# A change to a kernel

A Trainium2 kernel in raw Bass. Each change is traced through the code before it is run; then its result is given, and at the end why.

## The inputs

From the reference program:

~~~python
kernel_name = 'mk_macaron_d1_jaxref_r8_d34b66'
~~~

The reference program's inputs, by name, type and shape:

~~~text
L0_attn_hidden_states: float32 [1, 2048, 512]
L0_attn_Wq: float32 [4096, 512]
L0_attn_Wk: float32 [1024, 512]
L0_attn_Wv: float32 [1024, 512]
L0_attn_Wo: float32 [512, 4096]
L0_attn_Wg: float32 [4096, 512]
L0_attn_Win: float32 [32, 512]
L0_attn_dt_bias: float32 [32]
L0_attn_A_log_bias: float32 [32]
L0_attn_gnorm_w: float32 [128]
L0_ffn_router_weight: float32 [64, 512]
L0_ffn_router_bias: float32 [64]
L0_ffn_expert_bias: float32 [64, 512]
~~~

## The kernel

This version passes the check below. Parts that the changes do not touch are left out, as marked.

~~~python
from contextlib import ExitStack
import numpy as np
import concourse.bass as bass
from concourse import mybir
F32 = mybir.dt.float32
BF16 = mybir.dt.bfloat16
ALU = mybir.AluOpType
ACT = mybir.ActivationFunctionType
AX = mybir.AxisListType
P = 128
HID = 512
KT = HID // P
H, KVH = 32, 8
G = H // KVH
L = 2048
NCH = L // P
BLK = 4
TB = BLK * P
NB = L // TB
NE = 64
TOPK = 8
EPS = 1e-5
GW = G * P
NPIECE = 2 + 3 * G
PK, PQ, PV_, PG, PO = 0, 1, 1 + G, 2 + G, 2 + 2 * G
NFILL = 2 + 2 * G
FILLS = {0: {"A": 0, "B": 1, "C": 2}, 1: {"A": 3, "B": 4, "C": 5}, 2: {"A": 6, "B": 7}, 3: {"A": 8, "C": 9}}
EARLY = {10: (0, 1), 11: (3,), 12: (6,), 13: (8,)}
MID = {10: (2,), 11: (4, 5), 12: (7,), 13: (9,)}
FIRST = len(FILLS[0])
def steps(last):
    return range(1, NCH if last else NCH + 1)
def filled(n, last):
    return {} if last and n // BLK == NB - 1 else FILLS[n % BLK]
def ring_order(last):
    seq = []
    for n in steps(last):
        f = filled(n, last)
        seq += [("F", n // BLK, f[x]) for x in "ABC" if x in f] + [("W", n - 1)]
    if last:
        seq.append(("W", NCH - 1))
    order = {u: r for r, u in enumerate(seq)}
    order[("W", -1)] = -1
    return order
def turn_order(last):
    seq = []
    for n in steps(last):
        seq.append(("Z", n - 1))
        if n % BLK == 1 and filled(n, last):
            seq.append(("K", n // BLK))
    if last:
        seq.append(("Z", NCH - 1))
    return {u: r for r, u in enumerate(seq)}
def cs_event(n):
    return n - (n + 1) // NCH
def in_event(n):
    return n - n // NCH - 1
def build(nc, x, cos, sin, masks, wall, rwt, rb, eb2, wint, dtb, alog, gn, out):
    with ExitStack() as ctx:
        def sb(name, shape, dt=F32):
            return ctx.enter_context(nc.sbuf_tensor(name, shape, dt))
        class Sem:
            def __init__(self, name, per=0, before=0, free=0):
                self.sem = ctx.enter_context(nc.semaphore(name))
                self.per, self.base, self.free = per, before + free, free
            def at(self, g, idx):
                assert self.base + idx >= 0 or (isinstance(g, int) and g * self.per + self.base + idx >= 0), "waits are above zero"
                return g * self.per + (self.base + idx + 1)
        ACC = sb("ACC", [P, NCH, HID])
        XTH = sb("XTH", [P, KT, L], BF16)
        XTL = sb("XTL", [P, KT, L], BF16)
        COS = sb("COS", [P, L])
        SIN = sb("SIN", [P, L])
        WH = sb("WH", [P, NPIECE, HID], BF16)
        WL = sb("WL", [P, NPIECE, HID], BF16)
        STAGE = sb("STAGE", [P, 2, HID])
        EG = sb("EG", [P, NCH * H])
        WJ = sb("WJ", [P, NCH * H])
        DT = sb("DT", [P, NCH * H])
        DCH = sb("DCH", [P, NCH * H])
        GH = sb("GH", [P, NCH * H], BF16)
        GL = sb("GL", [P, NCH * H], BF16)
        IDF = sb("IDF", [P, P])
        MB = sb("MB", [P, 3, P], BF16)
        DM = sb("DM", [P, G, P])
        HALF = sb("HALF", [P, G])
        EPSC = sb("EPSC", [P, G])
        GNH = sb("GNH", [P, 1])
        RWT = sb("RWT", [P, KT, NE])
        RB = sb("RB", [P, NE])
        EBH = sb("EBH", [P, HID], BF16)
        EBL = sb("EBL", [P, HID], BF16)
        BANK = [ctx.enter_context(nc.psum_tensor(f"B{i}", [P, 512], F32)) for i in range(8)]
        RING = BANK[0:2]
        B_S, B_D, B_PV, B_IN, B_CS, B_T = BANK[2:8]
        def memory(stack, tensors):
            return [stack.enter_context(nc.sbuf_tensor(name, shape, dt)) for name, shape, dt in tensors]
        with ExitStack() as over:
            MASKS, ONES, DTB, ALOG, SPD, GF = memory(over, (
                ("MASKS", [P, 3, P], F32), ("ONES", [P, P], F32), ("DTB", [P, H], F32), ("ALOG", [P, H], F32),
                ("SPD", [P, 2, 7, BLK * H], F32), ("GF", [P, NCH * H], F32)))
        MH = sb("MH", [P, G, P], BF16)
        ML = sb("ML", [P, G, P], BF16)
        PF = sb("PF", [P, GW])
        PH = sb("PH", [P, 2, GW], BF16)
        PL = sb("PL", [P, 2, GW], BF16)
        WVF = sb("WVF", [P, G, P])
        WVH = sb("WVH", [P, GW], BF16)
        WVL = sb("WVL", [P, GW], BF16)
        YF = sb("YF", [P, GW])
        SQ = sb("SQ", [P, G, P])
        SS = sb("SS", [P, G])
        RM = sb("RM", [P, G])
        RR = sb("RR", [P, G])
        ZTH = sb("ZTH", [P, GW], BF16)
        ZTL = sb("ZTL", [P, GW], BF16)
        ST = sb("ST", [P, GW])
        STH = sb("STH", [P, GW], BF16)
        STL = sb("STL", [P, GW], BF16)
# ... lines 120 to 131 left out
        QH = sb("QH", [P, 2, G, TB], BF16)
        QL = sb("QL", [P, 2, G, TB], BF16)
        KH = sb("KH", [P, 2, TB], BF16)
        KL = sb("KL", [P, 2, TB], BF16)
        KDH = sb("KDH", [P, 2, TB], BF16)
        KDL = sb("KDL", [P, 2, TB], BF16)
        VF = sb("VF", [P, 2, TB])
        VH = sb("VH", [P, 2, TB], BF16)
        VL = sb("VL", [P, 2, TB], BF16)
        G2 = sb("G2", [P, BLK + 1, GW])
        QS = sb("QS", [P, 2, TB])
        QF = sb("QF", [P, 2, TB])
        KF = sb("KF", [P, TB])
        TH = sb("TH", [P, GW])
        LTF, TRIF = MASKS[:, 0, :], MASKS[:, 1, :]
        LTB, TRIB, IDB = MB[:, 0, :], MB[:, 1, :], MB[:, 2, :]
# ... lines 148 to 179 left out
        sin_ready = Sem("sin_ready", NB * 5)
        ql_ready = Sem("ql_ready", NB * 2, free=2)
        m_ready = Sem("m_ready", NCH)
        dm_ready = Sem("dm_ready", NCH)
        wvf_ready = Sem("wvf_ready", NCH - 1, free=4)
        wvl_ready = Sem("wvl_ready", NCH - 1, free=1)
        pl_ready = Sem("pl_ready", NCH, free=1)
        rm_ready = Sem("rm_ready", NCH, free=1)
        rr_ready = Sem("rr_ready", NCH)
        wh_ready, wl_ready = Sem("wh_ready", PO), Sem("wl_ready", PO)
        woh_ready, wol_ready = Sem("woh_ready", G), Sem("wol_ready", G, free=2)
        w_landed = [Sem(f"w_landed{i}") for i in range(2)]
        f_bs, f_mv, f_ve, f_rstd, f_nmr = ([Sem(f"{n}{w}", 1) for w in range(2)] for n in (
            "f_bs", "f_mv", "f_ve", "f_rstd", "f_nmr"))
        f_xn = [Sem(f"f_xn{w}", 4) for w in range(2)]
        f_tp, f_xnt, f_lg, f_mx, f_mr, f_nm, f_ex = (Sem(n, k) for n, k in (
            ("f_tp", 4), ("f_xnt", 4), ("f_lg", 1), ("f_mx", 1), ("f_mr", 1), ("f_nm", 1), ("f_ex", 1)))
        f_gate, f_l = Sem("f_gate", 9), Sem("f_l", 1)
        f_wt, f_wtc, f_mix, f_ax, f_acc = (Sem(n, k) for n, k in (
# ... lines 199 to 202 left out
        d_series = Sem("d_series", 13)
        a_ready = Sem("a_ready")
        x_landed = [Sem(f"x_landed{i}") for i in range(NB)]
        c_landed = Sem("c_landed")
        rope_landed = Sem("rope_landed")
        out_sent = Sem("out_sent")
        const_pool, const_dve, const_act = Sem("const_pool"), Sem("const_dve"), Sem("const_act")
        attn_done = Sem("attn_done")
        block = ctx.enter_context(nc.Block())
        def mm3(out_, ah, al, bh, bl, first, last):
            nc.tensor.matmul(out_, ah, bh, start=first, stop=False)
            nc.tensor.matmul(out_, ah, bl, start=False, stop=False)
            return nc.tensor.matmul(out_, al, bh, start=False, stop=last)
        def bank(use):
            return RING[(use + NFILL + FIRST) % 2]
        def v_use(b):
            return ring_order(False)[("F", b - 1, PV_)] if b else PV_ - NFILL - FIRST
        def gate_use(b):
            return ring_order(False)[("F", b - 1, NFILL - 1)] if b else -1 - FIRST
        def k_use(b):
            return turn_order(False)[("K", b - 1)] if b else -1
        @block.sync
        def _(sp):
            for k in range(NB):
                sp.dma_start(ACC[:, k * BLK:(k + 1) * BLK, :], x[k]).then_inc(x_landed[k].sem, 16)
                if k == 0:
                    for dst, src in ((MASKS[:, :, :], masks), (IDF[:, :], masks[:, 2 * P:3 * P]), (RWT[:, :, :], rwt),
                                     (RB[:, :], rb), (EBF[:, :], eb2), (WINF[:, :, :], wint), (DTB[:, :], dtb),
                                     (ALOG[:, :], alog), (GN[:, :], gn)):
                        sp.dma_start(dst, src).then_inc(c_landed.sem, 16)
            sp.dma_start(COS[:, :], cos).then_inc(rope_landed.sem, 16)
            sp.dma_start(SIN[:, :], sin).then_inc(rope_landed.sem, 16)
            def load_weights(g):
                for i in range(NPIECE):
                    if 2 <= i < PO + 2:
                        sp.wait_ge(wl_ready.sem, wl_ready.at(g, i - 2))
                    else:
                        sp.wait_ge(wol_ready.sem, wol_ready.at(g, (i - 2 - PO) if i > PO else i - 2))
                    sp.dma_start(STAGE[:, i % 2, :], wall[g, i] if isinstance(g, int)
                                 else wall[bass.ds(g, 1), i].rearrange("a p n -> (a p) n")).then_inc(w_landed[i % 2].sem, 16)
            load_weights(0)
            with sp.Fori(1, KVH) as g:
                load_weights(g)
            for k in range(NB):
                sp.wait_ge(f_acc.sem, f_acc.at(NB + k, 3))
                sp.dma_start(out[k], ACC[:, k * BLK:(k + 1) * BLK, :]).then_inc(out_sent.sem, 16)
            sp.wait_ge(out_sent.sem, 16 * NB)
        def chunks_of(f):
            return ACC[:, f % NB * BLK:(f % NB + 1) * BLK, :]
        def dve_stats(dve, w, f):
# ... lines 253 to 258 left out
            A = chunks_of(f)
# ... lines 260 to 266 left out
        def pool_rstd(pool, w, f):
            pool.wait_ge(f_mv[w].sem, f_mv[w].at(f, 0))
            if f:
                pool.wait_ge(f_xn[w].sem, f_xn[w].at(f - 1, 3))
            nc.gpsimd.tensor_tensor(VE[:, w, :], MV[:, w, :, 1], EPSC[:, :], ALU.add)
            nc.gpsimd.tensor_scalar(NMR[:, w, :], MV[:, w, :, 0], -1.0, None, ALU.mult).then_inc(f_ve[w].sem, 1)
            pool.wait_ge(f_ve[w].sem, f_ve[w].at(f, 0))
            nc.gpsimd.tensor_tensor(RSTD[:, w, :], VE[:, w, :], HALF[:, 0:BLK], ALU.pow).then_inc(f_rstd[w].sem, 1)
            pool.wait_ge(f_rstd[w].sem, f_rstd[w].at(f, 0))
            nc.gpsimd.tensor_tensor(NMR[:, w, :], NMR[:, w, :], RSTD[:, w, :], ALU.mult).then_inc(f_nmr[w].sem, 1)
        def act_normalise(act, w, f):
            act.wait_ge(f_nmr[w].sem, f_nmr[w].at(f, 0))
            if w == 1:
                act.wait_ge(f_ax.sem, f_ax.at(f, 3))
            elif 2 <= f < NB + 2:
                act.wait_ge(f_tp2.sem, f_tp2.at(min(f - 2, NB - 1), 3))
            elif f >= NB + 2:
                act.wait_ge(f_ax.sem, f_ax.at(f - 2, 3))
            A = chunks_of(f)
            for i in range(BLK):
                nc.scalar.activation(XN[:, f % 2, i, :], A[:, i, :], ACT.Identity, bias=NMR[:, w, i:i + 1],
                                     scale=RSTD[:, w, i:i + 1]).then_inc(f_xn[w].sem, 1)
        def pe_turn(pe, f):
            for i in range(BLK):
                pe.wait_ge(f_xn[0].sem, f_xn[0].at(f, i))
                if 2 <= f < NB:
                    pe.wait_ge(f_xtl.sem, f_xtl.at(f - 2, i))
                elif f >= NB + 2:
                    pe.wait_ge(f_acc.sem, f_acc.at(f - 2, i))
                elif f % NB:
                    pe.wait_ge(f_xnt.sem, f_xnt.at(f - 1, i))
                for k in range(KT):
                    ins = nc.tensor.transpose(BANK[i][:, k * P:(k + 1) * P], XN[:, f % 2, i, k * P:(k + 1) * P], IDF[:, :])
                ins.then_inc(f_tp.sem, 1)
        def act_turned(act, f):
            for i in range(BLK):
                act.wait_ge(f_tp.sem, f_tp.at(f, i))
                nc.scalar.activation(XNT[:, i, :], BANK[i][:, :], ACT.Copy).then_inc(f_xnt.sem, 1)
        def pe_logits(pe, f):
            if f:
                pe.wait_ge(f_l.sem, f_l.at(f - 1, 0))
            for i in range(BLK):
                pe.wait_ge(f_xnt.sem, f_xnt.at(f, i))
                for k in range(KT):
                    ins = nc.tensor.matmul(BANK[4][:, i * NE:(i + 1) * NE], XNT[:, i, k * P:(k + 1) * P], RWT[:, k, :],
                                           start=(k == 0), stop=(k == KT - 1))
            ins.then_inc(f_lg.sem, 1)
        def dve_gate(dve, f):
# ... lines 315 to 343 left out
            dve.wait_ge(f_gate.sem, f_gate.at(f, 7))
            nc.vector.tensor_tensor(WHL[:, :, NE:2 * NE], WN[:, :, :], WHL[:, :, 0:NE], ALU.subtract).then_inc(f_gate.sem, 1)
        def act_exp(act, f):
            act.wait_ge(f_nm.sem, f_nm.at(f, 0))
            act.wait_ge(f_l.sem, f_l.at(f, 0))
            for i in range(BLK):
                ins = nc.scalar.activation(EX[:, i, :], LG[:, i, :], ACT.Exp, bias=NM[:, i:i + 1])
            ins.then_inc(f_ex.sem, 1)
        def pe_weights(pe, f):
            pe.wait_ge(f_gate.sem, f_gate.at(f, 8))
            WTP = BANK[5][:, 0:256].bitcast(BF16)
            for i in range(BLK):
                ins = nc.tensor.transpose(WTP[:, i * P:(i + 1) * P], WHL[:, i, :], IDB)
            ins.then_inc(f_wt.sem, 1)
        def act_weights(act, f):
            act.wait_ge(f_wt.sem, f_wt.at(f, 0))
            nc.scalar.activation(WT[:, :, :], BANK[5][:, 0:256].bitcast(BF16).rearrange("p (b t) -> p b t", b=BLK),
                                 ACT.Copy).then_inc(f_wtc.sem, 1)
        def pe_mix(pe, f):
            pe.wait_ge(f_wtc.sem, f_wtc.at(f, 0))
            for i in range(BLK):
                if (f + 1) % NB:
                    pe.wait_ge(f_xnt.sem, f_xnt.at(f + 1, i))
                nc.tensor.matmul(BANK[i][:, :], WT[:, i, :], EBH[:, :], start=True, stop=False)
                nc.tensor.matmul(BANK[i][:, :], WT[:, i, :], EBL[:, :], start=False, stop=True).then_inc(f_mix.sem, 1)
        def dve_add(dve, f):
            A = chunks_of(f)
            dve.wait_ge(f_xn[0].sem, f_xn[0].at(f, 3))
            for i in range(BLK):
                nc.vector.scalar_tensor_tensor(A[:, i, :], XN[:, f % 2, i, :], WS[:, i:i + 1], A[:, i, :],
                                               ALU.mult, ALU.add).then_inc(f_ax.sem, 1)
            for i in range(BLK):
                dve.wait_ge(f_ax.sem, f_ax.at(f, i))
                dve.wait_ge(f_mix.sem, f_mix.at(f, i))
                nc.vector.tensor_tensor(A[:, i, :], A[:, i, :], BANK[i][:, :], ALU.add).then_inc(f_acc.sem, 1)
        def pe_turn2(pe, f):
            for i in range(BLK):
                pe.wait_ge(f_xn[1].sem, f_xn[1].at(f, i))
                pe.wait_ge(f_acc.sem, f_acc.at(f, i))
                for k in range(KT):
                    ins = nc.tensor.transpose(BANK[i][:, k * P:(k + 1) * P], XN[:, f % 2, i, k * P:(k + 1) * P], IDF[:, :])
                ins.then_inc(f_tp2.sem, 1)
        def pe_dt(pe, f):
            for i in range(BLK):
                pe.wait_ge(f_xtl.sem, f_xtl.at(f, i))
                tok = f * TB + i * P
                for k in range(KT):
                    ins = mm3(BANK[6][:, (f * BLK + i) * H:(f * BLK + i + 1) * H],
                              XTH[:, k, tok:tok + P], XTL[:, k, tok:tok + P], WINH[:, k, :], WINL[:, k, :],
                              k == 0, k == KT - 1)
            ins.then_inc(d_dot.sem, 1)
        def act_turned2(act, f):
            for i in range(BLK):
                act.wait_ge(f_tp2.sem, f_tp2.at(f, i))
                nc.scalar.activation(XTH[:, :, f * TB + i * P:f * TB + (i + 1) * P],
                                     BANK[i][:, :].rearrange("p (k t) -> p k t", k=KT), ACT.Copy).then_inc(f_xth.sem, 1)
        def dve_turned2(dve, f):
            for i in range(BLK):
                dve.wait_ge(f_xth.sem, f_xth.at(f, i))
                tok = f * TB + i * P
                nc.vector.tensor_tensor(XTL[:, :, tok:tok + P], BANK[i][:, :].rearrange("p (k t) -> p k t", k=KT),
                                        XTH[:, :, tok:tok + P], ALU.subtract).then_inc(f_xtl.sem, 1)
        BH = BLK * H
        SPX, SPA, SPE, SP2, SPR, SPS, SPY = (SPD[:, :, i, :] for i in range(7))
        def by_head(T):
            return T[:, None, :].broadcast_to([P, BLK, H])
        def rows(ap):
            return ap.rearrange("p (c h) -> p c h", c=BLK)
        def dve_dt_in(dve, f):
            dve.wait_ge(d_dot.sem, d_dot.at(f, 0))
            nc.vector.tensor_tensor(rows(SPX[:, f % 2]), rows(BANK[6][:, f * BH:(f + 1) * BH]), by_head(DTB), ALU.add).then_inc(d_x.sem, 1)
            dve.wait_ge(d_x.sem, d_x.at(f, 0))
            nc.vector.scalar_tensor_tensor(SPA[:, f % 2], SPX[:, f % 2], -1.0, SPX[:, f % 2], ALU.mult, ALU.max).then_inc(d_abs.sem, 1)
        def act_dt_exp(act, f):
            act.wait_ge(d_abs.sem, d_abs.at(f, 0))
            nc.scalar.activation(SPE[:, f % 2], SPA[:, f % 2], ACT.Exp, scale=-1.0).then_inc(d_e.sem, 1)
# ... lines 420 to 443 left out
        def pool_dt(pool, f):
            cols = slice(f * BH, (f + 1) * BH)
            pool.wait_ge(d_g.sem, d_g.at(f, 0))
            nc.gpsimd.tensor_copy(GH[:, cols], GF[:, cols]).then_inc(d_gh.sem, 1)
            pool.wait_ge(d_gh.sem, d_gh.at(f, 0))
            nc.gpsimd.tensor_tensor(GL[:, cols], GF[:, cols], GH[:, cols], ALU.subtract).then_inc(d_gl.sem, 1)
        def pe_sums(pe, f):
            pe.wait_ge(d_g.sem, d_g.at(f, 0))
            if f:
                pe.wait_ge(d_exp.sem, d_exp.at(f - 1, 0))
            for j, lhs in enumerate((TRIF, LTF, ONES[:, :])):
                ins = nc.tensor.matmul(B_T[:, j * BH:(j + 1) * BH], lhs, GF[:, f * BH:(f + 1) * BH], start=True, stop=True)
            ins.then_inc(d_cum.sem, 1)
        def act_sums(act, f):
            act.wait_ge(d_cum.sem, d_cum.at(f, 0))
            for j, dst in enumerate((EG, WJ, DCH)):
                ins = nc.scalar.activation(dst[:, f * BH:(f + 1) * BH], B_T[:, j * BH:(j + 1) * BH], ACT.Exp)
            ins.then_inc(d_exp.sem, 1)
        def pool_wj(pool, f):
            cols = slice(f * BH, (f + 1) * BH)
            pool.wait_ge(d_exp.sem, d_exp.at(f, 0))
            nc.gpsimd.tensor_tensor(WJ[:, cols], WJ[:, cols], DT[:, cols], ALU.mult).then_inc(d_wj.sem, 1)
        @block.tensor
        def _(pe):
# ... lines 468 to 473 left out
            for k in range(NB):
# ... lines 475 to 483 left out
                pe_dt(pe, k)
            def wkt(piece, k):
                return WH[:, piece, k * P:(k + 1) * P], WL[:, piece, k * P:(k + 1) * P]
            def fill(g, b, item, use, fresh, gw):
                out_bank = bank(use)
                pe.wait_ge(ring_free.sem, ring_free.at(g, use - 2))
                t0 = b % NB * TB
                if fresh:
                    piece = item if item <= PV_ else PG + KT - 1
                    pe.wait_ge(wh_ready.sem, wh_ready.at(gw, piece))
                    pe.wait_ge(wl_ready.sem, wl_ready.at(gw, piece))
                if item < PV_:
                    for k in range(KT):
                        wh, wl = wkt(item, k)
                        ins = mm3(out_bank[:, :], wh, wl, XTH[:, k, t0:t0 + TB], XTL[:, k, t0:t0 + TB], k == 0, k == KT - 1)
                elif item == PV_:
                    for s in range(BLK):
                        for k in range(KT):
                            t = t0 + s * P
                            wh, wl = wkt(item, k)
                            ins = mm3(out_bank[:, s * P:(s + 1) * P], XTH[:, k, t:t + P], XTL[:, k, t:t + P], wh, wl,
                                      k == 0, k == KT - 1)
                else:
                    t = t0 + (item - PG) * P
                    for k in range(KT):
                        ins = mm3(out_bank[:, :], XTH[:, k, t:t + P], XTL[:, k, t:t + P], WH[:, PG + k, :], WL[:, PG + k, :],
                                  k == 0, k == KT - 1)
                ins.then_inc(ring_full.sem, 1)
            def turn_keys(g, b, use):
                pe.wait_ge(turn_free.sem, turn_free.at(g, use - 1))
                pe.wait_ge(qf_ready.sem, qf_ready.at(g, 5 * b))
                for s in range(BLK):
                    ins = nc.tensor.transpose(B_T[:, s * P:(s + 1) * P], KF[:, s * P:(s + 1) * P], IDF[:, :])
                ins.then_inc(kt_full.sem, 1)
# ... lines 518 to 561 left out
            def turn_z(g, n, use):
                pe.wait_ge(turn_free.sem, turn_free.at(g, use - 1))
                pe.wait_ge(z_ready.sem, z_ready.at(g, n))
                for h in range(G):
                    ins = nc.tensor.transpose(B_T[:, h * P:(h + 1) * P], YF[:, h * P:(h + 1) * P], IDF[:, :])
                ins.then_inc(zt_full.sem, 1)
            def project_out(g, n, use, turn_use):
                pe.wait_ge(ring_free.sem, ring_free.at(g, use - 2))
                pe.wait_ge(zth_ready.sem, zth_ready.at(g, n))
                pe.wait_ge(turn_free.sem, turn_free.at(g, turn_use))
                for h in range(G):
                    if n % NCH == 0:
                        pe.wait_ge(woh_ready.sem, woh_ready.at(g, n // NCH * G + h))
                        pe.wait_ge(wol_ready.sem, wol_ready.at(g, n // NCH * G + h))
                    c = slice(h * P, (h + 1) * P)
                    ins = mm3(bank(use)[:, :], ZTH[:, c], ZTL[:, c], WH[:, PO + h, :], WL[:, PO + h, :], h == 0, h == G - 1)
                ins.then_inc(ring_full.sem, 1)
# ... lines 579 to 585 left out
            def step(g, n, last, first=False):
                b, s = divmod(n, BLK)
                ring, turn = ring_order(last), turn_order(last)
                def slot(x):
                    if x in filled(n, last):
                        item = filled(n, last)[x]
                        fill(g, b + 1, item, item - FIRST if first else ring[("F", b, item)], b == NB - 1, g + 1)
                if not (last and n == NCH - 1):
                    scores(g, n + 1)
                slot("A")
                if not first:
                    turn_z(g, n - 1, turn[("Z", n - 1)])
                attend(g, n)
                slot("B")
                slot("C")
                if s == 1 and filled(n, last):
                    turn_keys(g, b + 1, turn[("K", b)])
                if not first:
                    project_out(g, n - 1, ring[("W", n - 1)], turn[("Z", n - 1)])
# ... lines 605 to 623 left out
        def _(act):
# ... lines 625 to 630 left out
            def split_hi(g, i):
                act.wait_ge(w_landed[i % 2].sem, g * (NPIECE // 2 * 16) + (i // 2 + 1) * 16)
                if i < PO:
                    nc.scalar.activation(WH[:, i, :], STAGE[:, i % 2, :], ACT.Copy).then_inc(wh_ready.sem, 1)
                else:
                    k = i - PO
                    nc.scalar.activation(WH[:, i, :], STAGE[:, k % 2, :], ACT.Copy, scale=GNH[:, 0:1]).then_inc(woh_ready.sem, 1)
            def last_use(g, i):
                order = ring_order(False)
                act.wait_ge(ring_full.sem, ring_full.at(g, order[("F", NB - 2, i if i <= PV_ else NFILL - 1)]))
            def swap(g, b, j, use):
                sl = (j + 1) % 2
                act.wait_ge(ring_full.sem, ring_full.at(g, use))
                act.wait_ge(qf_ready.sem, qf_ready.at(g, 5 * b + j - (2 if j else 1)))
                nc.scalar.activation(QS[0:64, sl, :], bank(use)[64:128, :], ACT.Copy)
                nc.scalar.activation(QS[64:128, sl, :], bank(use)[0:64, :], ACT.Copy).then_inc(swap_ready.sem, 1)
            def hi(g, b, j):
                act.wait_ge(qf_ready.sem, qf_ready.at(g, 5 * b + j))
                act.wait_ge(inter_full.sem, inter_full.at(g, in_event(4 * (b - 1) - 1)))
                if j:
                    ins = nc.scalar.activation(QH[:, b % 2, j - 1, :], QF[:, (j - 1) % 2, :], ACT.Copy)
                else:
                    ins = nc.scalar.activation(KH[:, b % 2, :], KF[:, :], ACT.Copy)
                ins.then_inc(qh_ready.sem, 1)
            def values(g, b, use):
                act.wait_ge(ring_full.sem, ring_full.at(g, use))
                act.wait_ge(intra_full.sem, intra_full.at(g, 4 * (b - 1) - 1))
                act.wait_ge(wvf_ready.sem, wvf_ready.at(g, cs_event(4 * (b - 1) - 1)))
                nc.scalar.activation(VF[:, b % 2, :], bank(use)[:, :], ACT.Copy)
                nc.scalar.activation(VH[:, b % 2, :], bank(use)[:, :], ACT.Copy).then_inc(v_ready.sem, 1)
            def gate(g, b, s, use, before):
                act.wait_ge(ring_full.sem, ring_full.at(g, use))
                act.wait_ge(ring_free.sem, ring_free.at(g, before))
                nc.scalar.activation(TH[:, :], bank(use)[:, :], ACT.Tanh, scale=0.5).then_inc(tanh_ready.sem, 1)
            def keys_hi(g, b):
                act.wait_ge(kt_full.sem, kt_full.at(g, b))
                act.wait_ge(cs_full.sem, cs_full.at(g, cs_event(4 * (b - 1) - 1)))
                nc.scalar.activation(KDH[:, b % 2, :], B_T[:, :], ACT.Copy).then_inc(kdh_ready.sem, 1)
            def decay(g, n):
                act.wait_ge(logdecay_full.sem, logdecay_full.at(g, n))
                act.wait_ge(ph_ready.sem, ph_ready.at(g, n - 1))
                act.wait_ge(pl_ready.sem, pl_ready.at(g, n - 1))
                nc.scalar.activation(PF[:, :], B_D[:, :], ACT.Exp).then_inc(decay_ready.sem, 1)
            def p_hi(g, n):
                act.wait_ge(p_ready.sem, p_ready.at(g, n))
                act.wait_ge(intra_full.sem, intra_full.at(g, n - 2))
                nc.scalar.activation(PH[:, n % 2, :], PF[:, :], ACT.Copy).then_inc(ph_ready.sem, 1)
            def wv_hi(g, n):
                if n % NCH == NCH - 1:
                    return
                act.wait_ge(wvf_ready.sem, wvf_ready.at(g, cs_event(n)))
                act.wait_ge(cs_full.sem, cs_full.at(g, cs_event(n - 1)))
                nc.scalar.activation(WVH[:, :], WVF[:, :, :].rearrange("p h e -> p (h e)"), ACT.Copy).then_inc(wvh_ready.sem, 1)
            def state_hi(g, n):
                if n % NCH == NCH - 1:
                    return
                act.wait_ge(st_ready.sem, st_ready.at(g, cs_event(n)))
                act.wait_ge(inter_full.sem, inter_full.at(g, in_event(n)))
                nc.scalar.activation(STH[:, :], ST[:, :], ACT.Copy).then_inc(sth_ready.sem, 1)
            def square(g, n):
                act.wait_ge(y_ready.sem, y_ready.at(g, n))
                act.wait_ge(ss_ready.sem, ss_ready.at(g, n - 1))
                nc.scalar.activation(SQ[:, :, :].rearrange("p h e -> p (h e)"), YF[:, :], ACT.Square,
                                         scale=float(P) ** -0.5).then_inc(sq_ready.sem, 1)
            def zt_hi(g, n, before):
                act.wait_ge(zt_full.sem, zt_full.at(g, n))
                act.wait_ge(ring_full.sem, ring_full.at(g, before))
                nc.scalar.activation(ZTH[:, :], B_T[:, :], ACT.Copy).then_inc(zth_ready.sem, 1)
# ... lines 699 to 735 left out
            def step(g, n, last, first=False):
                b, s = divmod(n, BLK)
                ring = ring_order(last)
                def slot(x, part):
                    if x not in filled(n, last):
                        return
                    item = filled(n, last)[x]
                    use = item - FIRST if first else ring[("F", b, item)]
                    if item < PV_:
                        (swap(g, b + 1, item, use) if part == 0 else hi(g, b + 1, item))
                    elif part == 0 and item == PV_:
                        values(g, b + 1, use)
                    elif part == 0:
                        gate(g, b + 1, item - PG, use, use - 1)
                def next_weights(when):
                    for i in () if last else when.get(n, ()):
                        last_use(g, i)
                        split_hi(g + 1, i)
                nxt = not (last and n == NCH - 1)
                if nxt:
                    decay(g, n + 1)
                if n == 1:
                    act.wait_ge(ring_full.sem, ring_full.at(g, -1))
                    for i in range(PO, PO + 2):
                        split_hi(g, i)
                if nxt:
                    p_hi(g, n + 1)
                if not first and (n - 1) % BLK == 0 and filled(n - 1, last):
                    hi(g, (n - 1) // BLK + 1, filled(n - 1, last)["C"])
                next_weights(EARLY)
                slot("A", 0)
                if not first:
                    zt_hi(g, n - 1, ring[("W", n - 2)])
                if nxt:
                    wv_hi(g, n + 1)
                next_weights(MID)
                if n == 1:
                    for i in range(PO + 2, NPIECE):
                        split_hi(g, i)
                slot("B", 0)
                square(g, n)
                state_hi(g, n)
                slot("A", 1)
                slot("C", 0)
                slot("B", 1)
                if s == 1 and filled(n, last):
                    keys_hi(g, b + 1)
            step(0, 0, False, True)
            with act.Fori(0, KVH - 1) as g:
                for n in steps(False):
                    step(g, n, False)
# ... lines 787 to 793 left out
            for f in range(NB, 2 * NB):
# ... lines 795 to 798 left out
                if f + 2 < 2 * NB:
                    act_normalise(act, 0, f + 2)
        @block.gpsimd
        def _(pool):
            for signal in (pl_ready, ql_ready, wvf_ready, wvl_ready, rm_ready):
                pool.sem_inc(signal.sem, signal.free)
            nc.gpsimd.memset(HALF[:, :], -0.5).then_inc(const_pool.sem, 1)
            nc.gpsimd.memset(EPSC[:, :], EPS).then_inc(const_pool.sem, 1)
            pool.wait_ge(const_pool.sem, 2)
            def split_lo(g, i):
                pool.wait_ge(wh_ready.sem, wh_ready.at(g, i))
                nc.gpsimd.tensor_tensor(WL[:, i, :], STAGE[:, i % 2, :], WH[:, i, :], ALU.subtract).then_inc(wl_ready.sem, 1)
            def times_sin(g, b, j):
                sl = (j + 1) % 2
                pool.wait_ge(swap_ready.sem, swap_ready.at(g, 5 * b + j))
                t0 = b % NB * TB
                nc.gpsimd.tensor_tensor(QS[:, sl, :], QS[:, sl, :], SIN[:, t0:t0 + TB], ALU.mult).then_inc(sin_ready.sem, 1)
            def lo(g, b, j):
                pool.wait_ge(qh_ready.sem, qh_ready.at(g, 5 * b + j))
                if j:
                    ins = nc.gpsimd.tensor_tensor(QL[:, b % 2, j - 1, :], QF[:, (j - 1) % 2, :], QH[:, b % 2, j - 1, :], ALU.subtract)
                else:
                    ins = nc.gpsimd.tensor_tensor(KL[:, b % 2, :], KF[:, :], KH[:, b % 2, :], ALU.subtract)
                ins.then_inc(ql_ready.sem, 1)
            def tab(T, g, n):
                at = n % NCH * H + n // NCH * G
                return T[:, at + g * G:at + (g + 1) * G] if isinstance(g, int) else T[:, bass.ds(g * G + at, G)]
            def masked_g(g, n):
                pool.wait_ge(logdecay_full.sem, logdecay_full.at(g, n - 1))
                tri = TRIB[:, None, :].broadcast_to([P, G, P])
                nc.gpsimd.tensor_tensor(MH[:, :, :], tri, tab(GH, g, n)[:, :, None].broadcast_to([P, G, P]), ALU.mult)
                nc.gpsimd.tensor_tensor(ML[:, :, :], tri, tab(GL, g, n)[:, :, None].broadcast_to([P, G, P]), ALU.mult).then_inc(m_ready.sem, 1)
            def masked_dt(g, n):
                pool.wait_ge(p_ready.sem, p_ready.at(g, n - 1))
                nc.gpsimd.tensor_tensor(DM[:, :, :], TRIB[:, None, :].broadcast_to([P, G, P]),
                                        tab(DT, g, n)[:, :, None].broadcast_to([P, G, P]), ALU.mult).then_inc(dm_ready.sem, 1)
            def weighted_v(g, n):
                if n % NCH == NCH - 1:
                    return
                b, s = divmod(n, BLK)
                pool.wait_ge(wvh_ready.sem, wvh_ready.at(g, cs_event(n - 1)))
                pool.wait_ge(wvl_ready.sem, wvl_ready.at(g, cs_event(n - 1)))
                if s == 0:
                    pool.wait_ge(v_ready.sem, v_ready.at(g, b))
                nc.gpsimd.tensor_tensor(WVF[:, :, :], VF[:, b % 2, None, s * P:(s + 1) * P].broadcast_to([P, G, P]),
                                            tab(WJ, g, n)[:, :, None].broadcast_to([P, G, P]), ALU.mult).then_inc(wvf_ready.sem, 1)
            def wv_lo(g, n):
                if n % NCH == NCH - 1:
                    return
                pool.wait_ge(wvh_ready.sem, wvh_ready.at(g, cs_event(n)))
                pool.wait_ge(cs_full.sem, cs_full.at(g, cs_event(n - 1)))
                nc.gpsimd.tensor_tensor(WVL[:, :], WVF[:, :, :].rearrange("p h e -> p (h e)"), WVH[:, :], ALU.subtract).then_inc(wvl_ready.sem, 1)
            def p_lo(g, n):
                pool.wait_ge(ph_ready.sem, ph_ready.at(g, n))
                nc.gpsimd.tensor_tensor(PL[:, n % 2, :], PF[:, :], PH[:, n % 2, :], ALU.subtract).then_inc(pl_ready.sem, 1)
            def inv_rms(g, n):
                pool.wait_ge(ss_ready.sem, ss_ready.at(g, n))
                nc.gpsimd.tensor_tensor(RM[:, :], SS[:, :], EPSC[:, :], ALU.add).then_inc(rm_ready.sem, 1)
                pool.wait_ge(rm_ready.sem, rm_ready.at(g, n))
                pool.wait_ge(z_ready.sem, z_ready.at(g, n - 1))
                nc.gpsimd.tensor_tensor(RR[:, :], RM[:, :], HALF[:, :], ALU.pow).then_inc(rr_ready.sem, 1)
            pool_rstd(pool, 0, 0)
            pool_rstd(pool, 0, 1)
# ... lines 862 to 888 left out
            def step(g, n, last):
                b, s = divmod(n, BLK)
                def sine(x):
                    if filled(n, last).get(x, PV_) < PV_:
                        times_sin(g, b + 1, filled(n, last)[x])
                nxt = not (last and n == NCH - 1)
                if not (last and n >= NCH - 2):
                    masked_g(g, n + 2)
                if nxt:
                    p_lo(g, n + 1)
                if n and (n - 1) % BLK <= 1 and filled(n - 1, last):
                    lo(g, (n - 1) // BLK + 1, filled(n - 1, last)["A"])
                for i in () if last else EARLY.get(n, ()):
                    split_lo(g + 1, i)
                if nxt:
                    weighted_v(g, n + 1)
                sine("A")
                if nxt:
                    wv_lo(g, n + 1)
                if not (last and n >= NCH - 2):
                    masked_dt(g, n + 2)
                for i in () if last else MID.get(n, ()):
                    split_lo(g + 1, i)
                sine("B")
                inv_rms(g, n)
                sine("C")
            step(0, 0, False)
            with pool.Fori(0, KVH - 1) as g:
                for n in steps(False):
                    step(g, n, False)
            for n in steps(True):
                step(KVH - 1, n, True)
            pool.wait_ge(attn_done.sem, 1)
            for f in range(NB, 2 * NB):
                pool_rstd(pool, 0, f)
        @block.vector
        def _(dve):
            for signal in (ql2_ready, s_ready, p_ready, qf_ready, ring_free, turn_free, z_ready, wol_ready, inter_read, y_ready, ss_ready,
                           st_ready, stl_ready):
                dve.sem_inc(signal.sem, signal.free)
# ... lines 929 to 932 left out
            dve.wait_ge(const_act.sem, 2)
            nc.vector.tensor_tensor(EBL[:, :], EBF[:, :], EBH[:, :], ALU.subtract).then_inc(const_dve.sem, 1)
            nc.vector.tensor_tensor(WINL[:, :, :], WINF[:, :, :], WINH[:, :, :], ALU.subtract).then_inc(const_dve.sem, 2)
            dve_stats(dve, 0, 0)
            dve_stats(dve, 0, 1)
# ... lines 938 to 951 left out
            def tab(T, g, n):
                at = n % NCH * H + n // NCH * G
                return T[:, at + g * G:at + (g + 1) * G] if isinstance(g, int) else T[:, bass.ds(g * G + at, G)]
# ... lines 955 to 971 left out
            def q_lo(g, b, j):
                dve.wait_ge(qh_ready.sem, qh_ready.at(g, 5 * b + j))
                nc.vector.tensor_tensor(QL[:, b % 2, j - 1, :], QF[:, (j - 1) % 2, :], QH[:, b % 2, j - 1, :],
                                        ALU.subtract).then_inc(ql2_ready.sem, 1)
            def v_lo(g, b, use):
                dve.wait_ge(v_ready.sem, v_ready.at(g, b))
                dve.wait_ge(intra_full.sem, intra_full.at(g, 4 * (b - 1) - 1))
                nc.vector.tensor_tensor(VL[:, b % 2, :], bank(use)[:, :], VH[:, b % 2, :], ALU.subtract).then_inc(ring_free.sem, 1)
            def silu2(g, b, s, use):
                dve.wait_ge(tanh_ready.sem, tanh_ready.at(g, 4 * b + s))
                slot_of = s + b % 2 * (s == BLK - 1)
                dve.wait_ge(z_ready.sem, z_ready.at(g, 4 * (b - (2 if s == BLK - 1 else 1)) + s))
                nc.vector.scalar_tensor_tensor(G2[:, slot_of, :], TH[:, :], 1.0, bank(use)[:, :], ALU.add, ALU.mult).then_inc(ring_free.sem, 1)
            def keys_lo(g, b):
                dve.wait_ge(kdh_ready.sem, kdh_ready.at(g, b))
                dve.wait_ge(cs_full.sem, cs_full.at(g, cs_event(4 * (b - 1) - 1)))
                nc.vector.tensor_tensor(KDL[:, b % 2, :], B_T[:, :], KDH[:, b % 2, :], ALU.subtract).then_inc(turn_free.sem, 1)
            def decayed(g, n):
                dve.wait_ge(scores_full.sem, scores_full.at(g, n))
                dve.wait_ge(dm_ready.sem, dm_ready.at(g, n))
                dm = DM[:, :, :].rearrange("p h i -> p (h i)")
                nc.vector.tensor_tensor(dm, B_S[:, :], dm, ALU.mult).then_inc(s_ready.sem, 1)
                dve.wait_ge(s_ready.sem, s_ready.at(g, n))
                dve.wait_ge(decay_ready.sem, decay_ready.at(g, n))
                nc.vector.tensor_tensor(PF[:, :], dm, PF[:, :], ALU.mult).then_inc(p_ready.sem, 1)
            def combine(g, n):
                if n % NCH == 0:
                    dve.wait_ge(zt_full.sem, zt_full.at(g, n - 1))
                    dve.wait_ge(intra_full.sem, intra_full.at(g, n))
                    nc.vector.tensor_copy(YF[:, :], B_PV[:, :]).then_inc(y_ready.sem, 1)
                    return
                dve.wait_ge(inter_full.sem, inter_full.at(g, in_event(n)))
                dve.wait_ge(zt_full.sem, zt_full.at(g, n - 1))
                nc.vector.tensor_tensor(YF[:, :].rearrange("p (h e) -> p h e", h=G), B_IN[:, :].rearrange("p (h e) -> p h e", h=G),
                                            tab(EG, g, n)[:, :, None].broadcast_to([P, G, P]), ALU.mult).then_inc(inter_read.sem, 1)
                dve.wait_ge(inter_read.sem, inter_read.at(g, in_event(n)))
                dve.wait_ge(intra_full.sem, intra_full.at(g, n))
                nc.vector.tensor_tensor(YF[:, :], B_PV[:, :], YF[:, :], ALU.add).then_inc(y_ready.sem, 1)
            def update_state(g, n):
                if n % NCH == NCH - 1:
                    return
                dve.wait_ge(cs_full.sem, cs_full.at(g, cs_event(n)))
                dve.wait_ge(sth_ready.sem, sth_ready.at(g, cs_event(n - 1)))
                dve.wait_ge(stl_ready.sem, stl_ready.at(g, cs_event(n - 1)))
                if n % NCH == 0:
                    nc.vector.tensor_copy(ST[:, :], B_CS[:, :]).then_inc(st_ready.sem, 1)
                    return
                dc = tab(DCH, g, n)
                for h in range(G):
                    c = slice(h * P, (h + 1) * P)
                    ins = nc.vector.scalar_tensor_tensor(ST[:, c], ST[:, c], dc[:, h:h + 1], B_CS[:, c], ALU.mult, ALU.add)
                ins.then_inc(st_ready.sem, 1)
            def state_lo(g, n):
                if n % NCH == NCH - 1:
                    return
                dve.wait_ge(sth_ready.sem, sth_ready.at(g, cs_event(n)))
                dve.wait_ge(inter_full.sem, inter_full.at(g, in_event(n)))
                nc.vector.tensor_tensor(STL[:, :], ST[:, :], STH[:, :], ALU.subtract).then_inc(stl_ready.sem, 1)
            def sum_squares(g, n):
                dve.wait_ge(sq_ready.sem, sq_ready.at(g, n))
                dve.wait_ge(rm_ready.sem, rm_ready.at(g, n - 1))
                nc.vector.tensor_reduce(SS[:, :], SQ[:, :, :], AX.X, ALU.add).then_inc(ss_ready.sem, 1)
            def gated(g, n):
                b, s = divmod(n, BLK)
                dve.wait_ge(rr_ready.sem, rr_ready.at(g, n))
                if s == 0:
                    dve.wait_ge(ring_free.sem, ring_free.at(g, gate_use(b)))
                for h in range(G):
                    c = slice(h * P, (h + 1) * P)
                    ins = nc.vector.scalar_tensor_tensor(YF[:, c], YF[:, c], RR[:, h:h + 1], G2[:, s + b % 2 * (s == BLK - 1), c],
                                                         ALU.mult, ALU.mult)
                ins.then_inc(z_ready.sem, 1)
            def wo_lo(g, k):
                act_hi, stage = WH[:, PO + k, :], STAGE[:, k % 2, :]
                dve.wait_ge(woh_ready.sem, woh_ready.at(g, k))
                nc.vector.scalar_tensor_tensor(WL[:, PO + k, :], stage, GNH[:, 0:1], act_hi, ALU.mult, ALU.subtract).then_inc(wol_ready.sem, 1)
            def zt_lo(g, n, before):
                dve.wait_ge(zth_ready.sem, zth_ready.at(g, n))
                dve.wait_ge(ring_full.sem, ring_full.at(g, before))
                nc.vector.tensor_tensor(ZTL[:, :], B_T[:, :], ZTH[:, :], ALU.subtract).then_inc(turn_free.sem, 1)
            def add_out(g, n, use):
                dve.wait_ge(ring_full.sem, ring_full.at(g, use))
                nc.vector.tensor_tensor(ACC[:, n % NCH, :], ACC[:, n % NCH, :], bank(use)[:, :], ALU.add).then_inc(ring_free.sem, 1)
            for item in range(NFILL):
                use = item - NFILL - FIRST
                if item - 2 in (1, 2, 4):
# ... lines 1058 to 1069 left out
            def step(g, n, last, first=False):
                b, s = divmod(n, BLK)
                ring = ring_order(last)
                def slot(x, part):
                    if x not in filled(n, last):
                        return
                    item = filled(n, last)[x]
                    use = item - FIRST if first else ring[("F", b, item)]
                    if item < PV_:
                        rotate(g, b + 1, item, use, part)
                    elif part == 0 and item == PV_:
                        v_lo(g, b + 1, use)
                    elif part == 0:
                        silu2(g, b + 1, item - PG, use)
                if not (last and n == NCH - 1):
                    decayed(g, n + 1)
                if not first and filled(n - 1, last):
                    before = filled(n - 1, last)
                    if (n - 1) % BLK == 0:
                        rotate(g, (n - 1) // BLK + 1, before["C"], -1 if n == 1 else ring[("F", (n - 1) // BLK, before["C"])], 1)
                        q_lo(g, (n - 1) // BLK + 1, before["B"])
                        q_lo(g, (n - 1) // BLK + 1, before["C"])
                    elif (n - 1) % BLK == 1:
                        q_lo(g, (n - 1) // BLK + 1, before["B"])
                if n == 1:
                    for k in range(2):
                        wo_lo(g, k)
                if not first:
                    zt_lo(g, n - 1, ring[("W", n - 2)])
                slot("A", 0)
                combine(g, n)
                update_state(g, n)
                slot("A", 1)
                slot("B", 0)
                sum_squares(g, n)
                state_lo(g, n)
                if n == 1:
                    for k in range(2, G):
                        wo_lo(g, k)
                slot("C", 0)
                slot("B", 1)
                gated(g, n)
                if s == 1 and filled(n, last):
                    keys_lo(g, b + 1)
                if not first:
                    add_out(g, n - 1, ring[("W", n - 1)])
# ... lines 1116 to 1123 left out
            dve.wait_ge(ring_free.sem, ring_free.at(KVH - 1, ring_order(True)[("W", NCH - 1)]))
# ... lines 1125 to 1132 left out
def constants():
    f = np.float32
    inv = f(1.0) / np.power(f(10000.0), np.arange(0, P, 2, dtype=f) / f(P), dtype=f)
    ang = np.arange(L, dtype=f)[None, :] * np.concatenate([inv, inv])[:, None]
    cos, sin = np.cos(ang, dtype=f), np.sin(ang, dtype=f)
    sin[:P // 2] *= f(-1.0)
    t = np.arange(P)
    masks = np.concatenate([(t[:, None] > t[None, :]), (t[:, None] <= t[None, :]), (t[:, None] == t[None, :])], 1).astype(f)
    return cos, sin, masks
def kernel(**inputs):
# ... lines 1143 to 1145 left out
    def by_tile(w):
        return w.reshape(w.shape[0], KT, P).transpose(2, 1, 0)
# ... lines 1148 to 1166 left out
    aps = [nc.dram_tensor(k, v.shape, mybir.dt.from_np(v.dtype), kind="ExternalInput").ap() for k, v in arrays.items()]
    o = nc.dram_tensor("out", (NB, P, BLK, HID), F32, kind="ExternalOutput").ap()
# ... lines 1169 to 1172 left out
~~~

## The check

Each version is built for the chip and then run in the instruction-level simulator with its race detector on. The run must end, and the outputs must be finite and agree with the reference within bounds. A version can fail by a data race, a semaphore race, a deadlock, NaN or inf, wrong values, a read of memory that it has not written, or a refusal by the build. The simulator fills memory that was never written with NaN and refuses most reads of bytes that still belong to an earlier tile. The race detector takes semaphore waits and drains, with what follows from them, as order. Queue order serves between TensorE's matmuls and transposes, except in the row-tile case below; on another engine it does not order a compute instruction's write after an earlier compute instruction's read, whatever the distance. It also counts as data races, when nothing orders them, two engines on one PSUM bank and 32-partition quadrant, reads included; two matmuls from different row tiles of one tiling mode into one bank and quadrant; and two Pool instructions in which different Q7 cores both read or both write the same 16 partitions, the cores being counted from each operand's start partition. A wait on an engine's compute instruction covers its earlier compute instructions. Most reads of SBUF or PSUM bytes last written under another tensor's name are refused, padding included.

## Change 1, to the kernel above

~~~diff
--- before.py
+++ after.py
@@ -25,8 +25,8 @@
 PK, PQ, PV_, PG, PO = 0, 1, 1 + G, 2 + G, 2 + 2 * G
 NFILL = 2 + 2 * G
 FILLS = {0: {"A": 0, "B": 1, "C": 2}, 1: {"A": 3, "B": 4, "C": 5}, 2: {"A": 6, "B": 7}, 3: {"A": 8, "C": 9}}
-EARLY = {10: (0, 1), 11: (3,), 12: (6,), 13: (8,)}
-MID = {10: (2,), 11: (4, 5), 12: (7,), 13: (9,)}
+EARLY = {10: (0, 1), 11: (3, 4), 12: (6,), 13: (8,)}
+MID = {10: (2,), 11: (5,), 12: (7,), 13: (9,)}
 FIRST = len(FILLS[0])
 def steps(last):
     return range(1, NCH if last else NCH + 1)
@@ -186,7 +186,7 @@
         pl_ready = Sem("pl_ready", NCH, free=1)
         rm_ready = Sem("rm_ready", NCH, free=1)
         rr_ready = Sem("rr_ready", NCH)
-        wh_ready, wl_ready = Sem("wh_ready", PO), Sem("wl_ready", PO)
+        wh_ready, wl_early, wl_mid = Sem("wh_ready", PO), Sem("wl_early", PO // 2), Sem("wl_mid", PO // 2)
         woh_ready, wol_ready = Sem("woh_ready", G), Sem("wol_ready", G, free=2)
         w_landed = [Sem(f"w_landed{i}") for i in range(2)]
         f_bs, f_mv, f_ve, f_rstd, f_nmr = ([Sem(f"{n}{w}", 1) for w in range(2)] for n in (
@@ -209,6 +209,11 @@
         const_pool, const_dve, const_act = Sem("const_pool"), Sem("const_dve"), Sem("const_act")
         attn_done = Sem("attn_done")
         block = ctx.enter_context(nc.Block())
+        def wl_of(piece):
+            for signal, when in ((wl_early, EARLY), (wl_mid, MID)):
+                order = [i for n in sorted(when) for i in when[n]]
+                if piece in order:
+                    return signal, order.index(piece)
         def mm3(out_, ah, al, bh, bl, first, last):
             nc.tensor.matmul(out_, ah, bh, start=first, stop=False)
             nc.tensor.matmul(out_, ah, bl, start=False, stop=False)
@@ -235,7 +240,8 @@
             def load_weights(g):
                 for i in range(NPIECE):
                     if 2 <= i < PO + 2:
-                        sp.wait_ge(wl_ready.sem, wl_ready.at(g, i - 2))
+                        signal, k = wl_of(i - 2)
+                        sp.wait_ge(signal.sem, signal.at(g, k))
                     else:
                         sp.wait_ge(wol_ready.sem, wol_ready.at(g, (i - 2 - PO) if i > PO else i - 2))
                     sp.dma_start(STAGE[:, i % 2, :], wall[g, i] if isinstance(g, int)
@@ -491,7 +497,8 @@
                 if fresh:
                     piece = item if item <= PV_ else PG + KT - 1
                     pe.wait_ge(wh_ready.sem, wh_ready.at(gw, piece))
-                    pe.wait_ge(wl_ready.sem, wl_ready.at(gw, piece))
+                    signal, k = wl_of(piece)
+                    pe.wait_ge(signal.sem, signal.at(gw, k))
                 if item < PV_:
                     for k in range(KT):
                         wh, wl = wkt(item, k)
@@ -768,13 +775,16 @@
                     zt_hi(g, n - 1, ring[("W", n - 2)])
                 if nxt:
                     wv_hi(g, n + 1)
+                if filled(n, last).get("B", PG) < PG:
+                    slot("B", 0)
+                square(g, n)
+                state_hi(g, n)
                 next_weights(MID)
                 if n == 1:
                     for i in range(PO + 2, NPIECE):
                         split_hi(g, i)
-                slot("B", 0)
-                square(g, n)
-                state_hi(g, n)
+                if filled(n, last).get("B", 0) >= PG:
+                    slot("B", 0)
                 slot("A", 1)
                 slot("C", 0)
                 slot("B", 1)
@@ -807,7 +817,7 @@
             pool.wait_ge(const_pool.sem, 2)
             def split_lo(g, i):
                 pool.wait_ge(wh_ready.sem, wh_ready.at(g, i))
-                nc.gpsimd.tensor_tensor(WL[:, i, :], STAGE[:, i % 2, :], WH[:, i, :], ALU.subtract).then_inc(wl_ready.sem, 1)
+                nc.gpsimd.tensor_tensor(WL[:, i, :], STAGE[:, i % 2, :], WH[:, i, :], ALU.subtract).then_inc(wl_of(i)[0].sem, 1)
             def times_sin(g, b, j):
                 sl = (j + 1) % 2
                 pool.wait_ge(swap_ready.sem, swap_ready.at(g, 5 * b + j))
@@ -898,8 +908,6 @@
                     p_lo(g, n + 1)
                 if n and (n - 1) % BLK <= 1 and filled(n - 1, last):
                     lo(g, (n - 1) // BLK + 1, filled(n - 1, last)["A"])
-                for i in () if last else EARLY.get(n, ()):
-                    split_lo(g + 1, i)
                 if nxt:
                     weighted_v(g, n + 1)
                 sine("A")
@@ -907,10 +915,10 @@
                     wv_lo(g, n + 1)
                 if not (last and n >= NCH - 2):
                     masked_dt(g, n + 2)
+                sine("B")
+                inv_rms(g, n)
                 for i in () if last else MID.get(n, ()):
                     split_lo(g + 1, i)
-                sine("B")
-                inv_rms(g, n)
                 sine("C")
             step(0, 0, False)
             with pool.Fori(0, KVH - 1) as g:
@@ -1045,6 +1053,9 @@
                 act_hi, stage = WH[:, PO + k, :], STAGE[:, k % 2, :]
                 dve.wait_ge(woh_ready.sem, woh_ready.at(g, k))
                 nc.vector.scalar_tensor_tensor(WL[:, PO + k, :], stage, GNH[:, 0:1], act_hi, ALU.mult, ALU.subtract).then_inc(wol_ready.sem, 1)
+            def w_lo(g, i):
+                dve.wait_ge(wh_ready.sem, wh_ready.at(g, i))
+                nc.vector.tensor_tensor(WL[:, i, :], STAGE[:, i % 2, :], WH[:, i, :], ALU.subtract).then_inc(wl_early.sem, 1)
             def zt_lo(g, n, before):
                 dve.wait_ge(zth_ready.sem, zth_ready.at(g, n))
                 dve.wait_ge(ring_full.sem, ring_full.at(g, before))
@@ -1091,6 +1102,8 @@
                         q_lo(g, (n - 1) // BLK + 1, before["C"])
                     elif (n - 1) % BLK == 1:
                         q_lo(g, (n - 1) // BLK + 1, before["B"])
+                for i in () if last else EARLY.get(n, ()):
+                    w_lo(g + 1, i)
                 if n == 1:
                     for k in range(2):
                         wo_lo(g, k)
@@ -1100,9 +1113,12 @@
                 combine(g, n)
                 update_state(g, n)
                 slot("A", 1)
-                slot("B", 0)
+                if filled(n, last).get("B", PG) < PG:
+                    slot("B", 0)
                 sum_squares(g, n)
                 state_lo(g, n)
+                if filled(n, last).get("B", 0) >= PG:
+                    slot("B", 0)
                 if n == 1:
                     for k in range(2, G):
                         wo_lo(g, k)
~~~

### Trace

1. The diff, hunk by hunk.
   - EARLY/MID: piece 4 moves from `MID[11]` to `EARLY[11]`.
   - Semaphores: `wl_ready` (period PO) becomes `wl_early` and `wl_mid`, each with period `PO // 2`.
   - New `wl_of(piece)` returns a semaphore and the index of the piece in the EARLY or MID order.
   - `load_weights` on SP: the wait before loads 2..11 uses `wl_of(i - 2)`; it guards STAGE[:, i % 2, :].
   - `fill` on PE: the fresh wait uses `wl_of(piece)`; it guards WL.
   - ACT `step`: slot B for items below PG, `square` and `state_hi` move ahead of the MID weights; gate slot B stays after them.
   - Pool: `split_lo` increments `wl_of(i)[0]`; the EARLY loop is removed; MID moves behind `sine("B")` and `inv_rms`.
   - DVE: new `w_lo` writes WL from STAGE and WH and increments `wl_early`; it is called for EARLY after the q_lo calls; gate slot B moves behind `state_lo`.

2. Constants. H, KVH = 32, 8 give G = 4, so PV_ = 5, PG = 6, PO = 10, NPIECE = 14. NCH = 16, NB = 4. `PO // 2` is 5.

3. Lists in `wl_of`. EARLY after the change is 0, 1, 3, 4, 6, 8: six pieces. MID is 2, 5, 7, 9: four pieces. Does the period of 5 fit? `at` returns `g * self.per + (self.base + idx + 1)`. Each group raises `wl_early` by 6 and `wl_mid` by 4, since all ten pieces of a group are split once. The period disagrees with both. With five in each list, as before piece 4 moved, it would have fitted. The consequences need following by value.

4. Group 0. There g * per is 0, so the period drops out. Early waits are 1..6 and mid waits 1..4, each the ordinal of its piece. SP runs i = 2 (piece 0, early 1), i = 3 (early 2), i = 4 (piece 2, mid 1), i = 5 (piece 3, early 3), i = 6 (piece 4, early 4), i = 7 (piece 5, mid 2), i = 8 (early 5), i = 9 (mid 3), i = 10 (piece 8, early 6), i = 11 (piece 9, mid 4). The prologue that splits group 0 is partly left out, but SP cannot leave group 0 without seeing `wl_early` at 6 and `wl_mid` at 4. No fault follows from group 0's thresholds.

5. Group 1 on SP, in the Fori loop.
   - i = 0 waits `wol_ready.at(1, -2)` = 4 + (2 - 2 + 1) = 5: two free plus wo_lo pieces 0..2. Load 12, the last user of STAGE slot 0, has been read by DVE then. DMA of piece 0 into slot 0 starts.
   - i = 1 waits 6: wo_lo piece 3. DMA of piece 1 into slot 1 starts.
   - i = 2 waits `wl_of(0)` = (`wl_early`, 0): 5 + 1 = 6. The semaphore already holds 6 from group 0 (step 4). The first increment of group 1 would make it 7. The wait holds nothing back.
   - So `sp.dma_start(STAGE[:, i % 2, :], ...)` for piece 2 is issued into slot 0 straight after piece 1.

6. Does another line order piece 2's DMA after piece 0's? Between them SP waits only on `wol_ready` at 6, which concerns `wo_lo(0, 3)` in step n = 1 of group 0. Nothing on SP waits on `w_landed[0]`. The Trainium skill's page on DMA says two DMAs on one engine or queue are not ordered against each other and that only the completion semaphore orders them. Two DMA writes to STAGE[:, 0, :] are therefore unordered. This is a write against write on every schedule.

7. Do the readers of piece 0 stay clear? `split_hi(1, 0)` on ACT sits in `next_weights(EARLY)` at n = 10 of loop trip g = 0, and `w_lo(1, 0)` on DVE at the same step. SP issued piece 2 once `wo_lo(0, 3)` was done, which is at n = 1. ACT waits `w_landed[0]` at 112 + 16 = 128, and both DMAs add 16 to that same semaphore, so either one's increments can help meet it. The read of STAGE slot 0 is unordered against piece 2's write, and the wait is itself ambiguous. The bytes split as piece 0 could be those of piece 2.

8. Next trips. i = 3 waits early at 5 + 1 + 1 = 7, which piece 0's `w_lo` supplies; piece 1 would need 8. i = 4 waits `wl_mid.at(1, 0)` = 6. Group 0 left 4 and piece 2 makes 5. The sixth increment is piece 5 of group 1, whose load i = 5 is behind this very wait on SP. Piece 5's `split_hi` waits for that load on `w_landed[1]`. This closes a cycle, so the run could not end either. It is reached only after `w_lo(1, 0)` at n = 10, well after the two DMAs of step 6. At the last group, piece 9 would ask for 35 + 4 = 39, against 32 ever given.

9. `fill` with the new waits. For gate items the piece is PG + KT - 1 = 9, now `wl_mid` only, while 6 and 8 come from DVE on `wl_early`. Are WL pieces 6 and 8 covered? In the intended counts, load 8 waits for piece 6 and precedes load 9, so piece 6 is covered through the landing of 9. Piece 8 is written by DVE at n = 13 behind `wh_ready`; PE's first fresh gate fill is at n = 14, behind `ring_free` increments that DVE issues in its own order, `add_out` of n = 13 being after `w_lo`. A wait on an engine's compute instruction covers its earlier compute instructions, so this suspicion closes where that increment is the one waited for.

10. New instruction operands. `w_lo` reads fp32 STAGE and bf16 WH in SBUF and writes bf16 WL in SBUF on VectorE; all three start at partition 0, so neither quadrant nor memory is at odds. WH is written by `split_hi`, which then raises `wh_ready`, whose per-group count of ten is unchanged. No new tensor is allocated, so space is untouched.

11. Moved blocks. On ACT, slot B at items 1 and 4 now precedes the MID splits, and DVE's rotate at B stays ahead of `sum_squares`. For items 7 (gate), ACT's `gate` follows `state_hi` and DVE's `silu2` follows `state_lo`; `square` waits `y_ready` from `combine`, which precedes both, so no cycle is seen there. Pool's MID splits after `inv_rms` wait on `wh_ready`, which ACT gives after `square`; `inv_rms` needs `sum_squares`, which needs that `square`. The order agrees. `rotate` is left out and is not relied on.

12. Weighing. The period of 5 against 6 and 4 is the fault. Its first effect is that SP writes piece 2 of group 1 over piece 0 in STAGE slot 0 with nothing between the two DMAs; this comes early in group 0's steps and on every schedule. The ambiguous `w_landed[0]` wait comes with its reader at n = 10, and the SP cycle on `wl_mid` after that. The forecast is a data race on STAGE, with the deadlock as the runner-up should the detector not speak first.

Verdict before the run: it fails with a data race (chance of passing: 2 in 100).

### Result

The version failed with a data race.

~~~text
RaceCondition: Single-core race (core 0)
WRITE(STAGE) without proper synchronization with prior op WRITE(STAGE) that updates w_landed0 to 128, but this WRITE only waited on w_landed0 >= 112. Both are SDMA packets (numbered per (queue, engine) ring, over the whole run, in the order their producers registered them): prior is packets on HWDGE queue of SP (qSPDynamicHW) engines 0,1,2,3,4,5,6,7,8,9,10,11,12,13,14,15 (#29 on engine 0); current is packets on HWDGE queue of SP (qSPDynamicHW) engines 0,1,2,3,4,5,6,7,8,9,10,11,12,13,14,15 (#31 on engine 0): same ring (engine 0), but no packet from #29 up to (not including) #31 carries DMB or W [cut]
Prior Instruction I-109 :  SP DMACopy out=[dt.float32@STAGE_set:[[1024, 128], [1, 512]], R64[SP_bcreg0_lo:SP_bcreg0_hi]] in=[dt.float32@in_wall_set:R[SP_tmp_107][[512, 128], [1, 512]], R64[SP_bcreg0_lo:SP_bcreg0_hi]] queue=qSPDynamicHW mode=Copy oob_is_err=True cce_op=AluOpType.bypass single_packet=False ant_dge_precooked=True  update:S[w_landed0]+=16
Current Instruction I-127 :  SP DMACopy out=[dt.float32@STAGE_set:[[1024, 128], [1, 512]], R64[SP_bcreg0_lo:SP_bcreg0_hi]] in=[dt.float32@in_wall_set:R[SP_tmp_125][[512, 128], [1, 512]], R64[SP_bcreg0_lo:SP_bcreg0_hi]] queue=qSPDynamicHW mode=Copy oob_is_err=True cce_op=AluOpType.bypass single_packet=False ant_dge_precooked=True  update:S[w_landed0]+=16
~~~

## Trying a fix

Steps 5 and 6 found this: the two WRITEs to STAGE are piece 0's load, raising w_landed0 to 128, and likely piece 2's, ordered only to 112. The message is cut. The repair is a period equal to each list: 6 for `wl_early`, 4 for `wl_mid`.

~~~diff
--- before.py
+++ after.py
@@ -187,5 +187,5 @@
         rm_ready = Sem("rm_ready", NCH, free=1)
         rr_ready = Sem("rr_ready", NCH)
-        wh_ready, wl_early, wl_mid = Sem("wh_ready", PO), Sem("wl_early", PO // 2), Sem("wl_mid", PO // 2)
+        wh_ready, wl_early, wl_mid = Sem("wh_ready", PO), Sem("wl_early", PO // 2 + 1), Sem("wl_mid", PO // 2 - 1)
         woh_ready, wol_ready = Sem("woh_ready", G), Sem("wol_ready", G, free=2)
         w_landed = [Sem(f"w_landed{i}") for i in range(2)]
~~~

In group 1 piece 2's load now waits for `wl_early` at 7, piece 0's `w_lo`, and piece 4's load for `wl_mid` at 5. Both SP and PE use `at`, so both are mended. The full protocol now runs for the first time: splits alternate between DVE and Pool, and piece 8 reaches PE's gate fill only through `v_lo`'s `ring_free` at n = 13. Followed through n = 10 to 13, no cycle appears; left-out lines remain the risk. Chance of passing: 88 in 100.

The patched version passed the check.

The pass confirms that periods of 6 and 4 suffice in the simulator; the patched version was not run on a chip. This cures the fault, adds no order beyond the intended waits and keeps the whole change, giving up no overlap. No other printed place needs mending. The forecast's "only through `v_lo`'s `ring_free`" is false: `project_out(g, 12)` also waits for `zt_lo`'s `turn_free`, which follows `w_lo` of piece 8 at n = 13.

## Why change 1 failed

The rule comes from the code: `per` in `at` must equal the increments per group. Before the change one `wl_ready` with period 10 and ten increments protected these lines, asking for 11 at piece 0 of group 1.

A chip would be harmed: piece 2 may replace piece 0 before `split_hi` reads it, and by the code's counts SP later stalls at `wl_mid` (not run).

The trace in hindsight. Steps 3, 5 and 6 decided it and hold: the counts per group, the wait already met, and the pair of DMAs that the message reports.

Step 9 closed conditionally on `add_out`. The increment that the item 6 fill at n = 14 needs, `use - 2`, is `v_lo`'s at n = 13; it too follows `w_lo`, so the closure holds.

Step 8's cycle on `wl_mid` is not shown by the failing run. The patched version lacks it: `wl_mid.at(1, 0)` is 5, and the last wait is 28 + 4 = 32. Its pass also supports step 11, which set `rotate` aside as left out.

To carry over. When one counting semaphore is split by lists of work, count each list after the same edit moves items between them, and compare it with the period at the first reuse in the second group, since the first group's waits hide a wrong period.
